# A change to a kernel

A Trainium2 kernel in raw Bass. Each change is traced through the code before it is run; then its result is given, and at the end why.

## The inputs

The reference program's inputs, by name, type and shape:

~~~text
L0_attn_x: float32 [8, 256, 128]
L0_attn_norm_w: float32 [128]
L0_attn_in_proj_w: float32 [772, 128]
L0_attn_conv_w: float32 [256, 4]
L0_attn_conv_b: float32 [256]
L0_attn_A_log: float32 [4]
L0_attn_D: float32 [4]
L0_attn_dt_bias: float32 [4]
L0_attn_out_proj_w: float32 [128, 256]
L0_ffn_norm_gamma: float32 [128]
L0_ffn_slot_norm_gamma: float32 [128]
L0_ffn_slot_embeds: float32 [8, 64, 128]
L0_ffn_w1: float32 [8, 128, 512]
L0_ffn_b1: float32 [8, 512]
L0_ffn_w2: float32 [8, 512, 128]
L0_ffn_b2: float32 [8, 128]
L0_c: float32 [8, 128]
L0_wmod: float32 [128, 768]
~~~

## The kernel

This version passes the check below. Parts that the changes do not touch are left out, as marked.

~~~python
import concourse.bass as bass
from concourse import mybir
from contextlib import ExitStack
def kernel_body(
    nc: bass.Bass,
    x: bass.AP,
    norm_w: bass.AP,
    in_proj_w: bass.AP,
    conv_w: bass.AP,
    conv_b: bass.AP,
    A_log: bass.AP,
    D: bass.AP,
# ... lines 13 to 24 left out
):
# ... lines 26 to 28 left out
    AX = mybir.AxisListType
# ... lines 30 to 34 left out
    E, S, _ = slot_embeds.shape
# ... lines 36 to 38 left out
    NT = L // P
# ... lines 40 to 44 left out
    W = BP * L
# ... lines 46 to 54 left out
    with ctx:
# ... lines 56 to 61 left out
        def wait(eng, s, j, it, k=None):
# ... lines 63 to 127 left out
        xnT = two("xnT", [P, W])
# ... lines 129 to 141 left out
        rshift = two("rshift", [P, NT], bf16)
        cshift = two("cshift", [P, MT], bf16)
        rcs = two("rcs", [P, MT])
        lt_sb = [t[:, 0:NT, :] for t in seg_e]
# ... lines 146 to 156 left out
        s_act0 = ctx.enter_context(nc.semaphore("s_act0"))
# ... lines 158 to 205 left out
        rshift_done = sem("rshift_done", 2)
# ... lines 207 to 255 left out
        def pipeline(eng, visits, once=()):
            todo = sorted([(turns[j + 2 * it], n, j, it) for n, (turns, _) in enumerate(visits)
                           for it in range(PASSES) for j in range(2)]
                          + [(turn, n, None, None) for n, (turn, _) in enumerate(once)])
            for _, n, j, it in todo:
# ... lines 261 to 263 left out
                visits[n][1](j, it)
# ... lines 265 to 354 left out
        def _(pool):
# ... lines 356 to 372 left out
            nc.gpsimd.tensor_tensor(blk[:, 0, :], ident[:, PART_ROW:PART_ROW + H],
                                    ident[:, PART_ROW + H:PART_ROW + 2 * H], ALU.add).then_inc(s_pool, 1)
            pool.wait_ge(s_pool, 15)
            nc.gpsimd.tensor_tensor(blk[:, 1, :], blk[:, 0, :],
                                    ident[:, PART_ROW + 2 * H:PART_ROW + 3 * H], ALU.add).then_inc(s_pool, 1)
# ... lines 378 to 382 left out
            def inverse_root(kind, done, at, ready, src, k, tiles):
                def visit(j, it):
                    wait(pool, done, j, it, k)
                    nc.gpsimd.tensor_scalar(root[j][:, tiles], src(j)[:, tiles],
                                            (LN_EPS, RMS_EPS, NORM_FLOOR ** 2 / DM)[kind], None,
                                            ALU.max if kind == 2 else ALU.add).then_inc(pool_own[1][j], 1)
# ... lines 389 to 396 left out
            def add_basis(j, it):
# ... lines 398 to 405 left out
                nc.gpsimd.tensor_tensor(basis[j][:, :, :], basis[j][:, :, :], xin[j][:, :, :], ALU.add
# ... lines 407 to 417 left out
            def softplus(j, it):
# ... lines 419 to 427 left out
                for k, to in ((0, DTH), (2, EDT), (4, PP)):
                    q = nc.gpsimd.tensor_scalar(d[:, to, :], d[:, U2, :], 2.0 * ATANH[k + 1], 2.0 * ATANH[k],
                                                ALU.mult, ALU.add)
# ... lines 431 to 434 left out
                nc.gpsimd.tensor_tensor(d[:, PP, :], d[:, PP, :], d[:, EDT, :], ALU.add).then_inc(pool_own[1][j], 1)
# ... lines 436 to 438 left out
                nc.gpsimd.tensor_tensor(d[:, PP, :], d[:, PP, :], d[:, DTH, :], ALU.add).then_inc(pool_own[1][j], 1)
# ... lines 440 to 442 left out
                nc.gpsimd.tensor_tensor(d[:, DTH, :], d[:, PP, :], d[:, VV, :], ALU.add).then_inc(pool_own[1][j], 1)
# ... lines 444 to 452 left out
            visits = [((0, 2, 19, 20), var_root1), ((1, 4, 21, 22), ms_root1), ((5, 7, 23, 26), softplus),
                      ((6, 8, 24, 27), add_basis), ((10, 9, 25, 28), gate_weights), ((11, 12, 29, 30), var_root(0)),
                      ((13, 16, 31, 34), var_root(1)), ((14, 17, 32, 35), ms_root(0)), ((15, 18, 33, 36), ms_root(1))]
            pipeline(pool, visits, once=[(3, slot_roots)])
# ... lines 457 to 460 left out
        def _(pe):
# ... lines 462 to 521 left out
            def project1(j, it):
# ... lines 523 to 526 left out
                for t in range(TP):
                    q = mm(b3[:, t * H:(t + 1) * H], xnT[j][:, tile_cols(t)], winT[:, DT0:ROWS])
                q.then_inc(proj_ps[1][j], 1)
                wait_before(pe, slots_done, j, it)
                mm(b0[:, :], winT[:, X0:X0 + P], xnT[j][:, :]).then_inc(proj_ps[1][j], 1)
                mm(b1[:, :], winT[:, X0 + P:X0 + 2 * P], xnT[j][:, :]).then_inc(proj_ps[1][j], 1)
                wait_before(pe, slotsT_done, j, it)
                mm(b2[:, :], winT[:, B0:B0 + P], xnT[j][:, :]).then_inc(proj_ps[1][j], 1)
            def project2(j, it):
                wait(pe, nabs_done, j, it)
                mm(bank[4 * j + 3][:, :], winT[:, C0:C0 + P], xnT[j][:, :]).then_inc(proj_ps[1][j], 1)
                wait(pe, xbc_done, j, it, 3)
                mm(bank[4 * j + 2][:, :], winT[:, Z0:Z0 + P], xnT[j][:, :]).then_inc(z_ps[1][j], 1)
            def project3(j, it):
                wait(pe, xbc_done, j, it, 4)
                mm(bank[4 * j + 3][:, :], winT[:, Z0 + P:Z0 + 2 * P], xnT[j][:, :]).then_inc(z_ps[1][j], 1)
# ... lines 543 to 643 left out
            def t_logits(bi):
                def visit(j, it):
# ... lines 646 to 650 left out
                    for m in range(MT):
                        o = by_slot(j, bi, m // 2)
                        for n in range(NT):
                            at = (m % 2) * L + n * P
                            q = nc.tensor.matmul(o[:, at:at + P], lt_sb[j][:, n, tile_cols(m)], ident[:, :],
# ... lines 656 to 660 left out
            def shifts(bi):
                def visit(j, it):
                    wait(pe, rshift_done, j, it, bi + 1)
# ... lines 664 to 670 left out
                    for m2 in range(2):
                        for n in range(NT):
                            q = nc.tensor.matmul(by_slot(j, bi, m2)[:, :].rearrange("p (m t) -> p m t", m=2)[:, :, tile_cols(n)],
                                                 rshift[j][:, n:n + 1].broadcast_to((P, P)),
# ... lines 675 to 697 left out
            visits = [((2, 7, 61, 64), t_xn), ((4, 9, 65, 68), project1), ((6, 11, 66, 70), project2),
# ... lines 699 to 718 left out
            pipeline(pe, visits, once=[(0, lambda: first_mods(1)), (1, mod_products), (3, t_wo), (5, t_slot_embeds),
# ... lines 720 to 769 left out
        def _(act):
# ... lines 771 to 790 left out
            def slot_squares():
                act.wait_ge(s_se, 16)
                for m in range(MT):
                    A(se_sq[:, :], se_nat[:, m, :], ACT.Square, scale=float(DM) ** -0.5,
                      accum_out=se_ss[:, m:m + 1]).then_inc(s_act0, 1)
# ... lines 796 to 822 left out
            def squares(j, unused, tiles):
                for t in tiles:
                    q = A(unused[:, t, 0:P], hh[j][:, t, :], ACT.Square, scale=float(DM) ** -0.5,
                          accum_out=ms[j][:, t:t + 1])
# ... lines 827 to 835 left out
            def copy_xnT(j, it):
                wait(act, xnT_ps, j, it)
                A(xnT[j][:, :], bank[4 * j + 3][:, :], ACT.Copy).then_inc(xnT_done[1][j], 1)
# ... lines 839 to 882 left out
            def copy_logits(bi):
                def visit(j, it):
                    for n in range(NT):
                        wait(act, lt_ps, j, it, 2 * bi + n + 1)
                        A(lt_sb[j][:, n, :], bank[4 * j + (2, 0)[bi] + n][:, :], ACT.Copy).then_inc(lt_done[1][j], 1)
# ... lines 888 to 905 left out
            visits = [((0, 6, 53, 56), mean_squares1), ((3, 12, 61, 65), copy_xnT), ((7, 14, 63, 68), exp_dt),
# ... lines 907 to 916 left out
            pipeline(act, visits, once=[(1, scale_win), (2, slot_squares), (4, unit_slots), (5, small_rows),
# ... lines 918 to 929 left out
        def _(dve):
            V = nc.vector
# ... lines 932 to 937 left out
            step0(V.tensor_copy(cT[:, :], bank[0][:, P:P + B]))
            assert n0[0] == DVE_C
            dve.wait_ge(s_act0, ACT_TANH)
            step0(V.scalar_tensor_tensor(cs[:, :], cs_t[:, :], 1.0, cT[:, :], ALU.add, ALU.mult))
            step0(V.tensor_scalar(cs[:, :], cs[:, :], 0.5, None, ALU.mult))
# ... lines 943 to 955 left out
            def statistics_of(j, it, layer, tiles, own, done_signal):
                for t in tiles:
                    q = V.bn_stats(bst[j][:, t, :], layer_input(layer, j, it, t))
                step(j, it, q, own)
                for t in tiles:
                    q = V.bn_aggr(mv[j][:, t, :], bst[j][:, t, :])
                q.then_inc(done_signal[1][j], 1)
            def statistics1(j, it):
# ... lines 964 to 972 left out
            def vectors():
                dve.wait_ge(s_pe0, PE_VEC)
                step0(V.tensor_copy(vecT[:, :], bank[0][:, 0:VR]))
                assert n0[0] == DVE_VEC
                step0(V.tensor_tensor(g_all[:, :], vecT[:, RG:RG + 1], vecT[:, RSG:RSG + 1], ALU.mult))
                assert n0[0] == DVE_G
            def gate_of(g, sg):
                step0(V.tensor_scalar(sg, g, 0.0, 2.0, ALU.is_ge, ALU.mult))
                V.tensor_scalar(sg, sg, 1.0, None, ALU.subtract)
                step0(V.scalar_tensor_tensor(g, g, -1.0, g, ALU.mult, ALU.max))
                step0(V.tensor_scalar(g, g, 0.25, None, ALU.max))
                step0(V.tensor_tensor(g, g, sg, ALU.mult))
            def rows_of_mods():
                dve.wait_ge(s_pe0, PE_ROWS)
                for g, o in ((0, bank[7]), (1, bank[4])):
                    q = V.tensor_copy(mod_rows[:, 3 * g:3 * g + 3, :], o[0:B, 0:3 * P].rearrange("b (m d) -> b m d", m=3))
# ... lines 989 to 999 left out
            def centre(j, it, layer, batches, own):
                for bi in batches:
                    for t in range(bi * NT, (bi + 1) * NT):
                        q = V.scalar_tensor_tensor(hh[j][:, t, :], layer_input(layer, j, it, t), mv[j][:, t, 0:1],
                                                   mod_of(j, it, bi, 3 * layer + 1), ALU.subtract, ALU.mult)
                step(j, it, q, own)
            def modulation(j, it, layer, batches):
                for bi in batches:
                    for t in range(bi * NT, (bi + 1) * NT):
                        q = V.scalar_tensor_tensor(hh[j][:, t, :], hh[j][:, t, :], root[j][:, t:t + 1],
                                                   mod_of(j, it, bi, 3 * layer), ALU.mult, ALU.add)
                return q
            def centre1(j, it):
# ... lines 1013 to 1018 left out
            def modulate1(j, it):
# ... lines 1020 to 1026 left out
            def unit1(j, it):
                wait(dve, root_done, j, it, 2)
                V.tensor_tensor(xntok[j][:, :, :], hh[j][:, :, :], root[j][:, :].unsqueeze(2).broadcast_to((P, TP, P)),
                                ALU.mult).then_inc(xn_done[1][j], 1)
            def unit2(bi):
                def visit(j, it):
                    wait(dve, ms_root_done, j, it, bi + 1)
                    V.tensor_tensor(xn2tok[j][:, of_batch(bi), 0:P], hh[j][:, of_batch(bi), :],
# ... lines 1035 to 1037 left out
            def dt_in(j, it):
                wait(dve, proj_ps, j, it, 1)
                d = dv[j]
                step(j, it, V.tensor_tensor(d[:, VV, :].rearrange("p (t h) -> p t h", h=H),
                                            bank[4 * j + 3][:, 0:TP * H].rearrange("p (t h) -> p t h", h=H),
                                            dtb_row[:, :].unsqueeze(1).broadcast_to((P, TP, H)), ALU.add))
                V.scalar_tensor_tensor(d[:, NABS, :], d[:, VV, :], -1.0, d[:, VV, :], ALU.mult, ALU.min
                                       ).then_inc(nabs_done[1][j], 1)
            def softplus_steps(j, it):
                wait(dve, edt_done, j, it)
                d = dv[j]
                yield V.tensor_scalar(d[:, U, :], d[:, EDT, :], 2.0, None, ALU.add)
                V.reciprocal(d[:, U, :], d[:, U, :]).then_inc(rec_done[1][j], 1)
            def conv_steps(j, it):
                for k in range(CT):
                    wait(dve, xbc_done, j, it, k + 1)
                    acc = xcT[j][:, k, :].rearrange("p (b t) -> p b t", b=BP)
                    src = bank[4 * j + k][:, :].rearrange("p (b t) -> p b t", b=BP)
                    for back in range(1, TAPS):
                        q = V.scalar_tensor_tensor(acc[:, :, back:L], src[:, :, 0:L - back],
                                                   convw[:, k, TAPS - 1 - back:TAPS - back],
                                                   acc[:, :, back:L], ALU.mult, ALU.add)
                        if back < TAPS - 1:
                            yield q
                    q.then_inc(conv_done[1][j], 1)
                    yield None
            def conv_and_softplus(j, it):
                name, sems = own_rest
                chains, last = [conv_steps(j, it), softplus_steps(j, it)], [0, 0]
                while any(chains):
                    for n in range(2):
                        if chains[n] is None:
                            continue
                        if last[n]:
                            wait(dve, own_rest, j, it, last[n])
                        last[n] = 0
                        try:
                            q = next(chains[n])
                        except StopIteration:
                            chains[n] = None
                            continue
                        if q is not None:
                            done[j][name] = done[j][name] % per_pass[name] + 1
                            last[n] = done[j][name]
                            q.then_inc(sems[j], 1)
            def parts(j, it):
                wait(dve, cum_ps, j, it)
                cum = bank[4 * j + 2][:, 0:TP * H].rearrange("p (t h) -> p t h", h=H)
                r = dv[j][:, PP, :].rearrange("p (t h) -> p t h", h=H)
                def part(i):
                    return Q[j][:, :, PART_ROW + i * H:PART_ROW + (i + 1) * H]
                step(j, it, V.tensor_copy(part(0), cum))
                step(j, it, V.tensor_tensor(r, cum, part(0), ALU.subtract))
                step(j, it, V.tensor_copy(part(1), r))
                step(j, it, V.tensor_tensor(r, r, part(1), ALU.subtract))
                V.tensor_copy(part(2), r).then_inc(parts_done[1][j], 1)
            def dt_times_x(j, it):
                for bi in range(BP):
                    wait(dve, xht_ps, j, it, bi + 1)
                    V.tensor_tensor(
                        dtx[j][:, bi * NT:(bi + 1) * NT, :].rearrange("p t (h d) -> p (t h) d", h=H),
                        bank[4 * j + bi][:, :].rearrange("p (g d) -> p g d", d=HD),
                        dv[j][:, DTH, bi * NT * H:(bi + 1) * NT * H].unsqueeze(2).broadcast_to((P, NT * H, HD)),
                        ALU.mult).then_inc(dtx_done[1][j], 1)
            def weigh(f):
                def visit(j, it):
                    bi, g = divmod(f, 3)
                    wait(dve, seg_done, j, it, f + 1)
                    if f >= 3:
                        wait(dve, y_ps, j, it, 1)
                    if g < 2:
                        n, s = 2, gm[j][:, bi, 0:2, :].rearrange("p n t -> p (n t)")
                    else:
                        n, s = H, gm[j][:, bi, 2, :]
                    w = 512 // n
                    V.tensor_tensor(seg_m[j][:, g, :].rearrange("p (h t) -> p h t", h=n),
                                    seg_e[j][:, g, :].rearrange("p (h t) -> p h t", h=n),
                                    s.unsqueeze(1).broadcast_to((P, n, w)), ALU.mult).then_inc(m_done[1][j], 1)
                return visit
            def gate(bi):
                def visit(j, it):
                    wait(dve, y_ps, j, it, bi + 1)
                    v = (slice(None), slice(None), slice(bi * L, (bi + 1) * L))
                    V.tensor_tensor(xhT[j][v], bank[4 * j + bi][:, :].rearrange("p (k t) -> p k t", k=CT), zsT[j][v],
                                    ALU.mult).then_inc(yg_done[1][j], 1)
                return visit
            def x1(bi):
                def visit(j, it):
                    wait(dve, basis_done, j, it, 1)
                    wait(dve, o_ps, j, it, bi + 1)
                    step(j, it, V.tensor_tensor(x1_tile(j, it, bi * NT, NT),
                                                bank[4 * j + bi][:, 0:L].rearrange("p (t d) -> p t d", t=NT),
                                                basis[j][:, of_batch(bi), :], ALU.add))
                return visit
            def token_max(bi):
                def visit(j, it):
                    wait(dve, lt_done, j, it, 2 * bi + 2)
                    with nc.allow_low_precision("the shift of a softmax"):
                        V.reduce_max(rshift[j][:, :], lt_sb[j][:, :, :], AX.X).then_inc(rshift_done[1][j], 1)
                return visit
            def slot_max(bi):
                def visit(j, it):
                    for m2 in range(2):
                        wait(dve, ls_ps, j, it, 2 * bi + m2 + 1)
                        with nc.allow_low_precision("the shift of a softmax"):
                            q = V.reduce_max(cshift[j][:, 2 * m2:2 * m2 + 2],
                                             bank[4 * j + (0, 2)[bi] + m2][:, :].rearrange("p (m t) -> p m t", m=2), AX.X)
                    q.then_inc(cshift_done[1][j], 1)
                return visit
            def norm_slots(bi):
                def visit(j, it):
                    ps = [bank[4 * j + (2, 0)[bi] + m2][:, 0:2 * (P + 1)].rearrange("p (m d) -> p m d", m=2) for m2 in range(2)]
                    for m2 in range(2):
                        wait(dve, slots_ps, j, it, 2 * bi + m2 + 1)
                        q = V.reciprocal(rcs[j][:, 2 * m2:2 * m2 + 2], ps[m2][:, :, P])
                    step(j, it, q)
                    for m2 in range(2):
                        q = V.tensor_tensor(slots[j][:, 2 * m2:2 * m2 + 2, :], ps[m2][:, :, 0:P],
                                            rcs[j][:, 2 * m2:2 * m2 + 2].unsqueeze(2).broadcast_to((P, 2, P)), ALU.mult)
                    q.then_inc(slots_done[1][j], 1)
                return visit
            visits = [((0, 4, 52, 57), statistics1), ((1, 5, 54, 59), centre1), ((2, 8, 58, 61), modulate1),
                      ((6, 11, 66, 68), unit1), ((10, 13, 71, 73), dt_in), ((12, 14, 72, 74), conv_and_softplus),
                      ((15, 16, 75, 77), parts), ((17, 21, 76, 81), dt_times_x), ((18, 24, 78, 84), weigh(0)),
                      ((19, 25, 79, 85), weigh(1)), ((20, 26, 80, 86), weigh(2)), ((22, 31, 82, 91), gate(0)),
                      ((23, 32, 83, 92), weigh(3)), ((27, 33, 87, 94), weigh(4)), ((28, 35, 88, 95), weigh(5)),
                      ((29, 37, 89, 96), x1(0)), ((30, 38, 90, 98), statistics2(0)),
                      ((34, 41, 93, 101), modulate2(0)), ((36, 42, 97, 102), gate(1)), ((39, 45, 99, 105), x1(1)),
                      ((40, 46, 100, 106), statistics2(1)), ((43, 48, 103, 108), modulate2(1)),
                      ((44, 50, 104, 109), unit2(0)), ((47, 53, 107, 111), unit2(1)),
                      ((49, 55, 110, 113), token_max(0)), ((51, 56, 112, 114), slot_max(0)),
                      ((60, 62, 115, 117), norm_slots(0)), ((63, 65, 116, 119), token_max(1)),
                      ((64, 67, 118, 120), slot_max(1)), ((69, 70, 121, 122), norm_slots(1))]
            pipeline(dve, visits, once=[(3, vectors), (7, rows_of_mods), (9, small_vectors)])
            dve.wait_ge(s_rows_bc, 48)
            for it in range(E // 2):
                for g in range(2):
                    dve.wait_ge(eo_ps, 2 * it + g + 1)
                    o = eo[:, 4 * g:4 * g + 4, it, 0:P]
                    V.tensor_tensor(o, bank[4 + 2 * (it % 2) + g][:, :].rearrange("p (b d) -> p b d", d=P),
                                    b2_bc[:, it, :].unsqueeze(1).broadcast_to((P, 4, P)), ALU.add).then_inc(eo_sum, 1)
                    dve.wait_ge(eo_sum, 2 * it + g + 1)
                    V.tensor_tensor(o, o, gate_bc[:, 4 * g:4 * g + 4, :], ALU.mult).then_inc(eo_done, 1)
            for it in range(B // 2):
                for j in range(2):
                    for n in range(NT):
                        t = (it * 2 + j) * NT + n
                        wait(dve, comb_out_ps, j, it, n + 1)
                        ps = bank[2 * j + n]
                        V.reciprocal(rden[j][:, n:n + 1], ps[:, P:P + 1]).then_inc(rden_done, 1)
                        dve.wait_ge(rden_done, t + 1)
                        V.scalar_tensor_tensor(x1tok[:, t, :], ps[:, 0:P], rden[j][:, n:n + 1],
                                               x1tok[:, t, :], ALU.mult, ALU.add).then_inc(y_out[1][j], 1)
_INS = ["L0_attn_x", "L0_attn_norm_w", "L0_attn_in_proj_w", "L0_attn_conv_w", "L0_attn_conv_b", "L0_attn_A_log",
        "L0_attn_D", "L0_attn_dt_bias", "L0_attn_out_proj_w", "L0_ffn_norm_gamma", "L0_ffn_slot_norm_gamma",
        "L0_ffn_slot_embeds", "L0_ffn_w1", "L0_ffn_b1", "L0_ffn_w2", "L0_ffn_b2", "L0_c", "L0_wmod"]
def kernel(**inputs):
    import numpy as _np
    import concourse.bacc as _bacc
    from concourse import mybir as _mybir
    from concourse.bass_utils import run_bass_kernel_spmd as _run
    nc = _bacc.Bacc("TRN2", target_bir_lowering=False, num_devices=1)
    arrays, args = {}, []
    for name in _INS:
        a = _np.ascontiguousarray(inputs[name])
        arrays[f"in_{name}_dram"] = a
        args.append(nc.dram_tensor(f"in_{name}_dram", a.shape, _mybir.dt.from_np(a.dtype), kind="ExternalInput").ap())
    shape = inputs["L0_attn_x"].shape
    args.append(nc.dram_tensor("out_0_dram", shape, _mybir.dt.float32, kind="ExternalOutput").ap())
    kernel_body(nc, *args)
    r = _run(nc, [arrays], core_ids=[0])
    return r.results[0]["out_0_dram"]
~~~

## The check

Each version is built for the chip and then run in the instruction-level simulator with its race detector on. The run must end, and the outputs must be finite and agree with the reference within bounds. A version can fail by a data race, a semaphore race, a deadlock, NaN or inf, wrong values, a read of memory that it has not written, or a refusal by the build. The simulator fills memory that was never written with NaN and refuses most reads of bytes that still belong to an earlier tile.

## Change 1, to the kernel above

~~~diff
--- before.py
+++ after.py
@@ -1133,7 +1133,9 @@
                 def visit(j, it):
                     wait(dve, lt_done, j, it, 2 * bi + 2)
                     with nc.allow_low_precision("the shift of a softmax"):
-                        V.reduce_max(rshift[j][:, :], lt_sb[j][:, :, :], AX.X).then_inc(rshift_done[1][j], 1)
+                        for n in range(NT):
+                            q = V.tensor_scalar(xnT[j][:, :], lt_sb[j][:, n, :], 0.0, None, ALU.add, ALU.max, accum_out=rshift[j][:, n:n+1])
+                        q.then_inc(rshift_done[1][j], 1)
                 return visit
             def slot_max(bi):
                 def visit(j, it):
~~~

### Trace

1. The single hunk is in `token_max(bi)`. One `V.reduce_max` over `lt_sb[j][:, :, :]` becomes NT `V.tensor_scalar` calls. Each reads `lt_sb[j][:, n, :]`, writes its elementwise result to `xnT[j][:, :]` and accumulates with `ALU.max` into `rshift[j][:, n:n+1]`. The last call increments `rshift_done[1][j]` once. No PSUM bank is touched.

2. Shapes. `by_slot` tiles use offsets `(m % 2) * L + n * P` in a 512-column bank, and `lt_sb[j][:, n, :]` is filled from a whole `bank[...][:, :]`, so it is 512 wide. With two L-wide halves per bank, L = 256 and NT = L // P = 2. `mm(b0[:, :], ..., xnT[j][:, :])` fills a whole bank, so W = 512. Output and input are both [128, 512]. The accumulator columns are 0:1 and 1:2 of `rshift` [P, NT]. All match.

3. Values. Trip n=0 computes lt + 0.0 and takes the maximum over 512 columns into column 0; n=1 does so into column 1. The old `AX.X` reduction gave the same two columns. Could the accumulator start at 0 instead of the first element? The Trainium skill does not say for max. If it did, the shift would be max(0, row max). `shifts` broadcasts that one rounded value into the logits, and a softmax tolerates a different common shift unless the maximum is far below zero. This stays a small risk.

4. Operand legality. Input, output and accumulator are all SBUF. The PSUM page names `tensor_scalar` with an accumulator output as an existing form. `op1` is `ALU.max` with the second scalar `None`, apparently naming the reduction. `rshift` is bf16, and the call remains inside `nc.allow_low_precision`. No printed line uses this exact form on Vector, so a builder check remains a residual risk rather than a shown fault.

5. Does the new write to `xnT` hit a live reader in the same pass? The printed readers are `project1`, `project2` and `project3`, all on PE. `token_max(0)` waits `lt_done` at 2, and `token_max(1)` at 4. `copy_logits` raises these after `wait(act, lt_ps, ...)`, which comes from the `logits` matmuls. The logits descend from `x1`, whose inputs pass through `gate` and `zsT`, hence through the Z matmuls of `project2` and `project3`. The TensorE page says matmuls complete in program order, so a logits completion covers the earlier xnT reads. Closed by data flow and `wait(dve, lt_done, j, it, 2 * bi + 2)`.

6. Does ACT's next-pass `copy_xnT` collide with `token_max(1)` of pass 0? `copy_xnT` waits `xnT_ps`, which `t_xn` raises from `xntok`, written by `unit1` with `xn_done`. On DVE, `unit1` for it=1 has turns 66 and 68; `token_max(1)` for it=0 has turns 63 and 65. For j=0, 63 precedes 66; for j=1, 65 precedes 68. DVE is strict FIFO, so `xn_done` comes after the scratch write. The wait inside `t_xn` is left out, though it must consume `xntok`. In pass 1, `token_max` turns 110, 113, 116 and 119 again follow that pass's projections.

7. Neighbours on the same engine. Trips n=0 and n=1 both write `xnT[j]` with nothing between. Neither reads it, so no stale value can be consumed. Is the bare overwrite a race? The FIFO Vector queue orders the two writes, and the DRAIN paragraph's warning concerns a read after a write. The final contents are never used: the next `copy_xnT` replaces them before any printed read.

8. Semaphore count. One `q.then_inc` after the loop leaves one increment per visit, matching `wait(pe, rshift_done, j, it, bi + 1)`: 1 for bi=0, 2 for bi=1. Does it cover column 0? Trip 0 comes earlier on the same in-order engine, so the last completion covers it. The `rshift` overwrite at bi=1 follows shifts(0) through the same `lt_done` wait as before, since the `logits` matmuls of bi=1 go through ACT to `lt_sb`; the exact PE turns are left out, and this ordering is not altered by the hunk.

9. Weighing. No printed line gives a conflict. The riskiest new access is the scratch write to `xnT[j]`. `wait(dve, lt_done, j, it, 2 * bi + 2)` closes it against PE, and the DVE turns 63 < 66 and 65 < 68, with `xn_done`, close it against ACT. Leftover doubt lies in the accumulate form and its bf16 target. The forecast is a pass.

Verdict before the run: it passes the check (chance of passing: 77 in 100).

### Result

The version failed with a data race.

~~~text
RaceCondition: Single-core race (core 0)
WRITE(xnT0) without proper synchronization with prior op WRITE(xnT0) which is DVE instruction #135, but this WRITE is only synchronized with DVE instructions through #131.
Prior Instruction I-2447 : DVE TensorScalarPtr wait:S[lt_done_0]>=2 out=[dt.float32@xnT0_set:[[512, 128], [1, 512]], dt.bfloat16@rshift0_set:[[2, 128], [1, 1]]] in=[dt.float32@seg_e0_set:[[1536, 128], [1, 512]], 0] op0=AluOpType.add reverse0=False op1=AluOpType.max reverse1=False apply_transpose=False is_tensor_scalar_addr=False is_scalar_tensor_tensor=False is_tensor_tensor_scan=False negate_second_output=False 
Current Instruction I-2448 : DVE TensorScalarPtr out=[dt.float32@xnT0_set:[[512, 128], [1, 512]], dt.bfloat16@rshift0_set+1:[[2, 128], [1, 1]]] in=[dt.float32@seg_e0_set+512:[[1536, 128], [1, 512]], 0] op0=AluOpType.add reverse0=False op1=AluOpType.max reverse1=False apply_transpose=False is_tensor_scalar_addr=False is_scalar_tensor_tensor=False is_tensor_tensor_scan=False negate_second_output=False  update:S[rshift_done_0]++1
~~~

## Trying a fix

The message names two writes of `xnT0`: I-2447, DVE #135, which waits for `lt_done_0` at 2 and fills `rshift0` column 0, and I-2448, which fills column 1. They are trips n=0 and n=1 of the new loop in `token_max(0)`. Both write all 512 columns of `xnT[j]`, and only the second increments `rshift_done`; I-2448 is covered only through DVE #131. Step 7 wrongly took queue order for completion. The line `V.tensor_scalar(xnT[j][:, :], ...)` set it off. A repair can make trip 1 wait for trip 0's completion. Counting both trips on `rshift_done` needs no other scratch, whose left-out uses are unknown: 4 increments per pass, and `shifts` then waits for 2 or 4. `token_max(1)` likely follows the wait in `step` of `norm_slots(0)`, so its first write is covered.

~~~diff
--- before.py
+++ after.py
@@ -204,5 +204,5 @@
         lt_ps = sem("lt_ps", 4)
         lt_done = sem("lt_done", 4)
-        rshift_done = sem("rshift_done", 2)
+        rshift_done = sem("rshift_done", 2 * NT)
         ls_ps = sem("ls_ps", 4)
         cshift_done = sem("cshift_done", 2)
@@ -661,5 +661,5 @@
             def shifts(bi):
                 def visit(j, it):
-                    wait(pe, rshift_done, j, it, bi + 1)
+                    wait(pe, rshift_done, j, it, (bi + 1) * NT)
                     wait(pe, cshift_done, j, it, bi + 1)
                     for n in range(NT):
@@ -1135,6 +1135,8 @@
                     with nc.allow_low_precision("the shift of a softmax"):
                         for n in range(NT):
-                            q = V.tensor_scalar(xnT[j][:, :], lt_sb[j][:, n, :], 0.0, None, ALU.add, ALU.max, accum_out=rshift[j][:, n:n+1])
-                        q.then_inc(rshift_done[1][j], 1)
+                            if n:
+                                wait(dve, rshift_done, j, it, bi * NT + n)
+                            V.tensor_scalar(xnT[j][:, :], lt_sb[j][:, n, :], 0.0, None, ALU.add, ALU.max,
+                                            accum_out=rshift[j][:, n:n+1]).then_inc(rshift_done[1][j], 1)
                 return visit
             def slot_max(bi):
~~~

Trip 1 now waits for count 1 or 3 of `rshift_done`, so trip 0's write has completed, and `shifts` waits for both columns at 2 or 4. The argument of `sem` is likely the count per pass, and a left-out waiter of `rshift_done` would see wrong counts. The accumulator's starting value and a hidden conflict over `xnT` also remain open. A pass is still the likelier outcome. Chance of passing: 76 in 100.

The patched version passed the check.

The run confirms the missing completion wait as the cause; the patched version was not run on a chip. The patch cures the fault and keeps the accumulate form, whose values agreed within the bounds. A separate scratch range for each trip would also keep the two writes apart, but it was not tried. The second argument of `sem` and the wait inside `step` were guesses at left-out lines; the pass fits both without testing either alone.

## Why change 1 failed

The rule comes from the message: the checker does not take DVE issue order as ordering two overlapping writes; a completion wait or an explicit drain must come between them. Before the change a single `V.reduce_max` wrote `rshift` and no scratch, so no two instructions of one visit wrote the same bytes.

On a chip this pair likely does no harm. The Trainium skill's Vector engine page describes a flush between ops, though no visibility fence. Whichever write lands last, no printed line reads these `xnT` bytes before `copy_xnT` replaces them, and the `rshift` columns are disjoint.

The trace in hindsight. Step 7 found the pair, then closed it with "The FIFO Vector queue orders the two writes". The DRAIN paragraph measures a read after a write, so it gives no ground for clearing a write after a write under the checker. Dead contents answer the value question, not the race question. The printed code showed the difference: the loops in `centre` and `statistics_of` that share one increment write disjoint `t` slices, whereas `xnT[j][:, :]` is the same range on both trips. The overlapping updates of `conv_steps` are separated by the wait in `conv_and_softplus`, though each of them also reads what the one before it wrote.

Step 9 repeated the error with "No printed line gives a conflict" and ranked the operand form as the leftover doubt. The patched version keeps that form with its bf16 target and passes, so the doubts of steps 3 and 4 did not decide the check. Step 6's turn comparisons 63 < 66 and 65 < 68 recount correctly. Step 8's single increment count is right but orders nothing between the two writes.

To carry over. When one instruction is split into a loop on DVE, check whether the trips write the same bytes, a discarded elementwise output included. This race detector needs a completion wait or an explicit drain between such overlapping writes, even when nobody reads the result.
